# A change to a kernel

A Trainium2 kernel in raw Bass. Each change is traced through the code before it is run; then its result is given, and at the end why.

## The inputs

From the reference program:

~~~python
kernel_name = 'mk_audio_tower_d1_tok_audfeat2048_r4_5f5965'
~~~

The reference program's inputs, by name, type and shape:

~~~text
x: float32 [64, 250, 64]
L0_tok_W: float32 [1024, 512]
L0_tok_b: float32 [512]
L0_tok_g1: float32 [1024]
L0_tok_b1: float32 [1024]
L0_tok_g2: float32 [512]
L0_tok_b2: float32 [512]
L0_attn_Wq: float32 [512, 512]
L0_attn_Wk: float32 [512, 512]
L0_attn_Wv: float32 [512, 512]
L0_attn_Wo: float32 [512, 512]
L0_attn_gamma: float32 [32]
L0_attn_beta: float32 [32]
L0_ffn_gate_w: float32 [64, 512]
L0_ffn_w_gate: float32 [64, 512, 352]
L0_ffn_w_up: float32 [64, 512, 352]
L0_ffn_w_down: float32 [64, 352, 512]
L0_ffn_sw_gate: float32 [512, 704]
L0_ffn_sw_up: float32 [512, 704]
L0_ffn_sw_down: float32 [704, 512]
~~~

## The kernel

This version passes the check below. Parts that the changes do not touch are left out, as marked.

~~~python
from contextlib import ExitStack
import concourse.bass as bass
from concourse import mybir
ALU = mybir.AluOpType
ACT = mybir.ActivationFunctionType
AX = mybir.AxisListType
F32 = mybir.dt.float32
F16 = mybir.dt.float16
U32 = mybir.dt.uint32
P = 128
SEQ = 15
TILE = 8 * SEQ
EPS_TOK, EPS = 1e-6, 1e-5
TOP = 6
CAP = 64
BANK = 512
def build(nc, x, x_cols, w_tok, b_tok, gb1, g2, b2, wq_t, wk_t, wv_t, wo_t, gamma, beta, gate_t,
          w_gate, w_up, w_down, sw_gate, sw_up, sw_down, out):
    TOK, IN = x.shape
    HID = w_tok.shape[1]
    TILES = TOK // TILE
    KI, KH = IN // P, HID // P
    D = gamma.shape[0]
    HEADS = HID // D
    E, _, I = w_gate.shape
    IC = [(c * P, min(P, I - c * P)) for c in range(-(-I // P))]
    SI = sw_gate.shape[1]
    ROW = HID + E
    ALL = TOK + CAP
    EPAIRS = E // 2
    ROUND = 4
# ... lines 32 to 37 left out
    with ctx:
# ... lines 39 to 41 left out
        def sem(name, first=0):
            s = ctx.enter_context(nc.semaphore(name))
            start[name] = first
            return s
        def done(eng, s, n, each=1):
            eng.wait_ge(s, (n + 1) * each + start[s.name])
        def reusable(eng, s, n, depth):
            assert start[s.name] >= depth
            eng.wait_ge(s, n + 1 + start[s.name] - depth)
        def held(eng, s, value, carrier):
            eng.wait_ge(s, value)
            eng.sem_inc(carrier, 1)
        bank = [ctx.enter_context(nc.psum_tensor(f"bank{i}", [P, BANK], F32)) for i in range(8)]
# ... lines 55 to 58 left out
        logits = sb("logits", [TILE, TILES, E])
        ident = sb("ident", [P, P])
        FULL = I // P
# ... lines 62 to 73 left out
        RING = 2 * GU + WD
# ... lines 75 to 77 left out
        wt = wmem[:, 0:KI * HID].rearrange("p (c n) -> p c n", c=KI)
# ... lines 79 to 81 left out
        wq, wk, wv, wo = (attn_w(i) for i in range(4))
        assert KH * SI <= KI * HID and KH * SI + 2 * len(HC) * HID <= 3 * KH * HID
        swg = wmem[:, 0:KH * SI].rearrange("p (c n) -> p c n", c=KH)
        swu = wmem[:, KI * HID:KI * HID + KH * SI].rearrange("p (c n) -> p c n", c=KH)
# ... lines 86 to 88 left out
        ring1 = sb("ring1", [P, RING])
# ... lines 90 to 92 left out
        work = sb("work", [P, WORK])
        def carve(part, words):
            a = work_words[part]
            work_words[part] += words
            assert work_words[part] <= WORK, (part, work_words)
            return work[:, a:a + words]
        xT = carve(0, KI * TILE).rearrange("p (c q) -> p c q", c=KI)
        xin = carve(0, IN).rearrange("p (c q) -> p c q", c=KI)
# ... lines 101 to 104 left out
        qk = carve(0, 2 * HID)
        sq = carve(0, 2 * HID)
        zi = sq[:, 0:KH * TILE]
# ... lines 108 to 117 stand in the diff
        slots = carve(0, TOP * CAP // 2).bitcast(F16).rearrange("p (k s) -> p k s", k=TOP)
        chosen = carve(0, TOP * E // 2).bitcast(F16).rearrange("p (k e) -> p k e", k=TOP)
# ... lines 120 to 129 left out
        xgT = [carve(2, KH * P).rearrange("p (c q) -> p c q", c=KH) for _ in range(2)]
        act = [carve(2, I) for _ in range(2)]
        hT = [carve(2, len(IC) * P).rearrange("p (c q) -> p c q", c=len(IC)) for _ in range(2)]
        ys = [carve(2, HID) for _ in range(ROUND)]
# ... lines 134 to 142 left out
        gam = sb("gam", [P, D])
        nb = sb("nb", [TILE, 4])
        bet = sb("bet", [TILE, D])
        eps_tok = sb("eps_tok", [P, 1])
        eps = sb("eps", [P, 1])
# ... lines 148 to 151 left out
        st_x = sb("st_x", [TILE, 2, 6])
# ... lines 153 to 166 left out
        mask = sb("mask", [TILE, E], F16)
        before = sb("before", [TILE, E], F16)
        upper = sb("upper", [TILE, TILE], F16)
        ones_b = sb("ones_b", [TILE, TILE], F16)
        token_no = sb("token_no", [TILE, 1])
# ... lines 172 to 174 left out
        token = sb("token", [P, EPAIRS])
# ... lines 176 to 182 left out
        xT_in = sem("xT_in")
# ... lines 184 to 188 left out
        w_qk_in = [sem(f"w_qk_in{i}") for i in range(2)]
        w_v_in = sem("w_v_in")
        gam_in = sem("gam_in")
        qk_fold = [sem(f"qk_fold{i}") for i in range(2)]
        bet_ok = sem("bet_ok")
# ... lines 194 to 199 stand in the diff
        consts = sem("consts")
        consts_v = sem("consts_v")
        x_st = sem("x_st"); x_mv = sem("x_mv"); x_sd = sem("x_sd"); x_rs = sem("x_rs")
        h_mm = sem("h_mm", 1)
        h_add = sem("h_add", 1)
        h_st = sem("h_st"); h_mv = sem("h_mv"); h_sd = sem("h_sd"); h_rs = sem("h_rs")
        h_g = sem("h_g"); h_b = sem("h_b")
        a_st = sem("a_st"); a_mv = sem("a_mv"); a_sd = sem("a_sd"); a_rs = sem("a_rs")
        a_nb = sem("a_nb"); r_nb = sem("r_nb")
# ... lines 209 to 211 left out
        qkv_mm = sem("qkv_mm", 3)
# ... lines 213 to 220 left out
        s_sq = sem("s_sq", 4)
        s_ok = sem("s_ok")
        pv_mm = sem("pv_mm", 1)
        z_add = sem("z_add"); z_inv = sem("z_inv")
# ... lines 225 to 233 left out
        lg_ev = sem("lg_ev", 2)
        x2T_ev = sem("x2T_ev", 2)
        sw_in = sem("sw_in")
        zero_out = sem("zero_out")
        rt = sem("rt")
        place_mm = sem("place_mm")
        idx_mm = sem("idx_mm", 1)
        list_add = sem("list_add", 3)
        rt_exp = sem("rt_exp")
# ... lines 243 to 250 left out
        xg_tp = sem("xg_tp", 2)
        xg_ev = sem("xg_ev", 1)
        g_mm = sem("g_mm", 2)
        u_mm = sem("u_mm", 2)
        silu = sem("silu", 2)
        h_ok = sem("h_ok", 1)
        h_tp = sem("h_tp", 2)
        hT_ev = sem("hT_ev", 1)
        y_mm = sem("y_mm", 2)
        y_ev = sem("y_ev", 1)
        added = sem("added")
        added_all = sem("added_all", 4)
        sx_cp = sem("sx_cp")
        sgu_mm = sem("sgu_mm")
        s_silu = sem("s_silu")
        sh_ok = sem("sh_ok")
        sh_tp = sem("sh_tp", 2)
        shT_ev = sem("shT_ev", 1)
        sy_mm = sem("sy_mm", 1)
        sy_ev = sem("sy_ev", 1)
# ... lines 271 to 275 left out
        def tile_rows(a, t, c):
            return a[bass.ds(t * TILE, TILE), :].rearrange("t (c q) -> t c q", c=c)
        def columns_of_x(t):
            return x_cols[bass.ds(t * P, P), :].rearrange("p (c q) -> p c q", c=KI)
        gamma_row = gamma.rearrange("(a d) -> a d", a=1)
# ... lines 281 to 301 left out
        def load_again(sp, slot, pieces, pair, turn_no, freed_by=None):
# ... lines 303 to 315 left out
        def bcast_head(r):
            return r[:, :].unsqueeze(1).to_broadcast([TILE, HEADS, D])
        def per_head(s):
# ... lines 319 to 355 stand in the diff
                    done(sp, h_mm, t + 2)
                    sp.dma_start(xT, columns_of_x(t + 3)).then_inc(xT_in, 16)
                if rows:
                    done(sp, x_mv, t + 3)
                    sp.dma_start(xin[0:TILE], tile_rows(x, t + 4, KI)).then_inc(x_in, 16)
# ... lines 361 to 363 left out
                done(sp, x2_ok, t)
                sp.dma_start(table[bass.ds(t * TILE, TILE), 0:HID].rearrange("t (c q) -> t c q", c=KH),
# ... lines 366 to 371 stand in the diff
                dense_turn(t, True, True)
            dense_turn(TILES - 4, True, False)
            done(sp, h_mm, TILES - 1)
            sp.dma_start(swg, sw_gate.rearrange("(p c) n -> p c n", p=P)).then_inc(sw_in, 16)
# ... lines 376 to 378 left out
            sp.dma_start(swu, sw_up.rearrange("(p c) n -> p c n", p=P)).then_inc(sw_in, 16)
# ... lines 380 to 504 left out
        def _(act_):
# ... lines 506 to 509 left out
            def root(k, before, after, t, e):
                done(act_, before, t)
                nc.scalar.activation(sd[:, k:k + 1], mv[:, k, 1:2], ACT.Sqrt, bias=e[0:TILE, 0:1])\
                    .then_inc(after, 1)
# ... lines 514 to 517 left out
            def v_taken(t):
                done(act_, qkv_mm, 3 * t + 2)
                if not isinstance(t, int) or t:
                    done(act_, pv_mm, t - 1)
                nc.scalar.copy(vv[0:TILE, :], bank[6][0:TILE, :]).then_inc(v_ev, 1)
# ... lines 523 to 535 left out
            def x2_normed(t):
                done(act_, r_nb, t)
                reusable(act_, x2_tp, t, 1)
                if not isinstance(t, int) or t:
                    act_.wait_ge(x2_out, 16 * t)
                nc.scalar.activation(x2[0:TILE], row_of_h(t), ACT.Identity, bias=nb[:, 3:4], scale=rs[:, 3:4])\
                    .then_inc(x2_ok, 1)
# ... lines 543 to 550 left out
            def scores_squared(t, groups):
                for g in groups:
                    done(act_, s_mm, t * KH + g)
                    nc.scalar.activation(att[0:TILE, g, :], score_bank[g][0:TILE, 0:4 * TILE],
                                         ACT.Square, scale=float(D) ** -0.5).then_inc(s_sq, 1)
            def x2_turned(t):
                done(act_, x2_tp, t)
                reusable(act_, lg_mm, t, 1)
                nc.scalar.copy(x2_now, by_chunk(bank[3])).then_inc(x2_ev, 1)
            def x2_kept(t):
# ... lines 561 to 592 stand in the diff
            nc.scalar.activation(warm[:, :], eps[:, :], ACT.Sqrt)
# ... lines 594 to 635 stand in the diff
                nc.scalar.activation(s_a[0:TILE, h, :], bank[5][0:TILE, 0:SH], ACT.Silu).then_inc(s_silu, 1)
            def s_turned(t, h):
# ... lines 638 to 644 left out
                               bank[7][0:SH - full * P, full * TILE:(full + 1) * TILE]).then_inc(shT_ev, 1)
            def s_result(t):
# ... lines 647 to 652 stand in the diff
                first = isinstance(p, int) and r == 0
                if q == ROUND - 1 and not first:
# ... lines 655 to 662 left out
                elif q == 1:
                    s_turned(r, 0)
# ... lines 665 to 678 stand in the diff
                for q in range(ROUND):
# ... lines 680 to 683 left out
        def _(v):
            for s in (h_add, qk_v, q_ev, o_ok, list_add, h_ok, hT_ev):
                v.sem_inc(s, start[s.name])
            nc.vector.memset(eps_tok[:, :], EPS_TOK)
            nc.vector.memset(eps[:, :], EPS)
# ... lines 689 to 697 stand in the diff
                nc.vector.bn_aggr(mv[:, 0, :], st_x[:, :, :].rearrange("p a b -> p (a b)")).then_inc(x_mv, 1)
# ... lines 699 to 704 left out
            def inverse(k, t, s_sd, s_rs):
                done(v, s_sd, t)
                nc.vector.reciprocal(rs[:, k:k + 1], sd[:, k:k + 1]).then_inc(s_rs, 1)
                done(v, s_rs, t)
# ... lines 709 to 717 left out
            def token_row(t):
                done(v, h_mm, t)
                row = H[:, bass.ds(t, 1), :]
                nc.vector.scalar_tensor_tensor(row, bank[2][0:TILE, :].unsqueeze(1), rs[:, 0:1],
                                               b_row[0:TILE, :].unsqueeze(1), ALU.mult, ALU.add).then_inc(h_add, 1)
            def token_stats(t):
                norm_stats(1, t, h_add, h_st, h_mv)
# ... lines 725 to 733 left out
            def scale_and_bias(k, t, s_sd, s_rs, s_nb):
                inverse(k, t, s_sd, s_rs)
                nc.vector.tensor_scalar(nb[:, k:k + 1], mv[:, k, 0:1], rs[:, k:k + 1], -1.0, ALU.mult, ALU.mult)\
                    .then_inc(s_nb, 1)
            def a_stats(t):
                norm_stats(2, t, h_b, a_st, a_mv)
                scale_and_bias(2, t, a_sd, a_rs, a_nb)
            def q_turned(t):
                done(v, qk_tp, 2 * t)
                reusable(v, s_mm, 4 * t + 3, 4)
                nc.vector.tensor_copy(qT, bank[0][:, 0:4 * TILE].rearrange("p (g q) -> p g q", g=KH)).then_inc(q_ev, 1)
            def divided(t):
                done(v, pv_mm, t)
                reusable(v, o_ok, t, 1)
                nc.vector.tensor_scalar(zi, bank[0][:, 0:4 * TILE], EPS, None, ALU.add).then_inc(z_add, 1)
# ... lines 749 to 751 left out
                reusable(v, o_mm, t, 1)
# ... lines 753 to 759 stand in the diff
                    bank[4 + b][0:TILE, :].rearrange("p (h d) -> p h d", d=D),
                    bcast_head(bet), ALU.add).then_inc(qk_g, 1)
            def heads_folded(i, steps):
                w = (wq, wk)[i].rearrange("p c (h d) -> p (c h) d", d=D)
                if 0 in steps:
                    v.wait_ge(gam_in, 16)
                    v.wait_ge(w_qk_in[i], 16)
                    nc.vector.tensor_tensor(w, w, gam[:, :].unsqueeze(1).to_broadcast([P, KH * HEADS, D]), ALU.mult)\
                        .then_inc(qk_fold[i], 1)
# ... lines 769 to 774 stand in the diff
            def beta_centred():
                v.wait_ge(rows_in, 64)
                nc.vector.tensor_reduce(hvar[:, 0:1], bet[:, :], AX.X, ALU.add).then_inc(bet_ok, 1)
                v.wait_ge(bet_ok, 1)
                nc.vector.tensor_scalar(hvar[:, 0:1], hvar[:, 0:1], 1.0 / D, None, ALU.mult).then_inc(bet_ok, 1)
# ... lines 780 to 782 left out
            def qk_variance(t):
                done(v, qk_sq, 2 * t + 1)
                nc.vector.tensor_reduce(hvar[:, :], heads(sq), AX.X, ALU.add).then_inc(qk_v, 1)
            def qk_scaled(t):
                done(v, qk_sd, t)
                nc.vector.reciprocal(hsd[:, :], hsd[:, :]).then_inc(qk_r, 1)
                done(v, qk_r, t)
                nc.vector.tensor_tensor(heads(qk), heads(qk), per_head(hsd[:, :]), ALU.mult).then_inc(qk_ok, 1)
            def residual(t):
                done(v, o_mm, t)
                row = H[:, bass.ds(t, 1), :]
                nc.vector.tensor_tensor(row, bank[3][0:TILE, :].unsqueeze(1), row, ALU.add).then_inc(r_add, 1)
                norm_stats(3, t, r_add, r_st, r_mv)
            def routed(t, n):
                return RT_STEPS * t + n
            def route_mask(t):
# ... lines 799 to 811 left out
                v.wait_ge(rt, routed(t, 6))
                reusable(v, idx_mm, t, 1)
                nc.vector.tensor_tensor(chosen[0:TILE], expert_no[:, :].unsqueeze(1).to_broadcast([TILE, TOP, E]),
                                        bestf[:, 0:TOP].unsqueeze(2).to_broadcast([TILE, TOP, E]), ALU.is_equal)\
                    .then_inc(rt, 1)
                v.wait_ge(rt, routed(t, 7))
                nc.vector.tensor_reduce(mask[:, :], chosen[0:TILE].rearrange("p k e -> p e k"), AX.X, ALU.max)\
                    .then_inc(rt, 1)
# ... lines 820 to 839 stand in the diff
            def s_gated(t, h):
# ... lines 841 to 876 stand in the diff
                nc.vector.memset(out_half[CAP * h:CAP * h + CAP, :], float(h * ALL - 1))
            for a in range(2):
                ins = nc.vector.tensor_scalar(row_of[:, a, :], ident[0:2, a:a + 1].to_broadcast([2, P]),
# ... lines 880 to 926 stand in the diff
                .then_inc(ls, 1)
            v.wait_ge(ls, 1)
            nc.vector.tensor_tensor(row_f[:, :], row_f[:, :], token[:, :], ALU.add).then_inc(ls, 1)
            v.wait_ge(ls, 2)
            nc.vector.tensor_scalar(row_in[:, :], row_f[:, :], -1.0, None, ALU.add)
            nc.vector.tensor_scalar(row_out[:, :], row_f[:, :], out_half[:, 0:1], None, ALU.add).then_inc(ls, 1)
# ... lines 933 to 960 left out
            def expert_turn(q, p, r):
# ... lines 962 to 965 left out
                if q < 2 and (looped or r > 0):
                    s_gated(r, q)
                if q == 1 and (looped or 0 < r < TILES - 1):
# ... lines 969 to 975 stand in the diff
                expert_turn(q, q, 0)
            with v.Fori(1, ROUNDS - 2) as r:
# ... lines 978 to 982 left out
        def _(pe):
# ... lines 984 to 987 left out
            def turned(b, of, n=KH):
                for c in range(n):
                    ins = pe.transpose(b[:, c * TILE:(c + 1) * TILE], of[0:TILE, c, :], id_t)
                return ins
            def product(b, of, w, n=KH, cols=HID):
                for c in range(n):
                    ins = pe.matmul(b[0:TILE, 0:cols], of[:, c, :], w[:, c, :], start=(c == 0), stop=(c == n - 1))
# ... lines 995 to 1006 stand in the diff
            def a_columns(t):
                done(pe, a_ok, t)
                if not isinstance(t, int) or t >= 2:
                    done(pe, r_add, t - 2)
                elif t:
                    done(pe, a_ev, t - 1)
                turned(bank[3], a_n).then_inc(a_tp, 1)
            def routed(t, n):
# ... lines 1015 to 1029 stand in the diff
            def qkv(t, parts):
                if 0 in parts:
                    done(pe, a_ev, t)
                    reusable(pe, s_sq, t * KH + 3, 4)
                for b in parts:
# ... lines 1035 to 1037 left out
                        else:
                            pe.wait_ge(w_v_in, 16)
# ... lines 1040 to 1047 stand in the diff
                done(pe, q_ev, t)
                done(pe, k_ev, t)
                done(pe, v_ev, t)
                for g in range(KH):
                    for j in range(4):
                        rows = slice(D * j, D * j + D)
                        ins = pe.matmul(score_bank[j][0:TILE, g * TILE:(g + 1) * TILE], kT[rows, g, :],
                                        qT[rows, g, :], start=True, stop=True, skip_group_check=True,
                                        tile_position=(D * j, 0))
                        if g == KH - 1:
# ... lines 1058 to 1063 stand in the diff
                    for b in range(KH):
                        h = 4 * b + j
                        rhs = att[0:TILE, j, b * TILE:(b + 1) * TILE]
                        pe.matmul(bank[7][D * b:D * b + D, cols], vv[0:TILE, h * D:(h + 1) * D], rhs,
                                  start=(j == 0), stop=True, skip_group_check=True, tile_position=(0, D * b))
                        ins = pe.matmul(bank[0][D * b:D * b + D, cols], ones[:, :], rhs,
# ... lines 1070 to 1079 stand in the diff
                if not isinstance(t, int) or t + 2 < TILES:
                    done(pe, a_ev, t + 2)
                turned(bank[3], x2).then_inc(x2_tp, 1)
            def gate_logits(t):
# ... lines 1084 to 1100 stand in the diff
                for c, (a, w) in enumerate(HC):
                    ins = pe.transpose(bank[7][0:w, c * TILE:(c + 1) * TILE], s_a[0:TILE, h, a:a + w], id_t)
                ins.then_inc(sh_tp, 1)
            def s_down(t, h):
                done(pe, shT_ev, 2 * t + h)
                for c, (a, w) in enumerate(HC):
                    k = h * len(HC) + c
                    ins = pe.matmul(bank[5][0:TILE, :], s_hT[0:w, k, :], swd[0:w, k, :],
# ... lines 1109 to 1143 stand in the diff
                ins = pe.matmul(bank[2][0:2, :], gb[:, c, :], wt[:, c, :], start=(c == 0), stop=(c == KI - 1))
            ins.then_inc(sums_mm, 1)
            done(pe, sums_ev, 0)
            done(pe, row_ok, 0)
# ... lines 1148 to 1169 stand in the diff
                for c in range(KH):
                    ins = pe.transpose(bank[2][:, c * P:(c + 1) * P], xg[q][:, c * P:(c + 1) * P], ident[:, :])
                ins.then_inc(xg_tp, 1)
# ... lines 1173 to 1204 left out
            def expert_turn(q, p, r):
# ... lines 1206 to 1215 left out
                if q < ROUND - 1 and (looped or r > 0):
# ... lines 1217 to 1221 left out
                    else:
                        s_inner(r, 1)
                        s_down(r, 0)
                if looped:
# ... lines 1226 to 1240 stand in the diff
                for q in range(ROUND):
                    expert_turn(q, ROUND * r + q, r)
# ... lines 1243 to 1253 left out
    rows = x[:, :n * per, :].reshape(x.shape[0] * n, n_in)
# ... lines 1255 to 1278 left out
~~~

## The check

Each version is built for the chip and then run in the instruction-level simulator with its race detector on. The run must end, and the outputs must be finite and agree with the reference within bounds. A version can fail by a data race, a semaphore race, a deadlock, NaN or inf, wrong values, a read of memory that it has not written, or a refusal by the build. The simulator fills memory that was never written with NaN and refuses most reads of bytes that still belong to an earlier tile.

## Change 1, to the kernel above

~~~diff
--- before.py
+++ after.py
@@ -108,10 +108,13 @@
         sums = sq[0:2, 0:HID]
         row_of = sq[0:2, HID:HID + 2 * P].rearrange("p (a n) -> p a n", a=2)
         head_mean = sq[:, HID + 2 * P:HID + 2 * P + KH * HEADS]
-        att = carve(0, KH * 4 * TILE).rearrange("p (g n) -> p g n", g=KH)
+        att_mem = carve(0, KH * 4 * TILE)
+        att = att_mem.rearrange("p (g n) -> p g n", g=KH)
         vv = carve(0, HID)
         oT = carve(0, KH * TILE).rearrange("p (c q) -> p c q", c=KH)
         x2_now = oT
+        x_first = [xin, qk.rearrange("p (c q) -> p c q", c=KI), att_mem[:, 0:IN].rearrange("p (c q) -> p c q", c=KI)]
+        xT_first = [xT, ring1[:, 0:KI * TILE].rearrange("p (c q) -> p c q", c=KI)]
         b2r = carve(0, HID)
         g2r = carve(0, HID)
         b_row = carve(0, HID)
@@ -194,6 +197,8 @@
         w_o_in = sem("w_o_in")
         small_in = sem("small_in")
         rows_in = sem("rows_in")
+        x_first_in = [sem(f"x_first_in{i}") for i in range(3)]
+        xT_first_in = [sem(f"xT_first_in{i}") for i in range(2)]
         x_in = sem("x_in")
         carry_p = sem("carry_p")
         carry_v = sem("carry_v")
@@ -319,37 +324,38 @@
             return s.unsqueeze(2).to_broadcast([TILE, 2 * HEADS, D])
         RT_MASK, RT_PLACE, RT_ONE_HOT, RT_STEPS = 8, 9, 12, 13
         RT_CHOICE = 3
+        def place_bank(t):
+            return bank[2] if isinstance(t, int) and t + 4 >= TILES else bank[0]
+        def list_bank(t):
+            return bank[4] if isinstance(t, int) and t + 3 >= TILES else bank[7]
         LISTED = 3
         ZEROED = 16 * (2 + ALL // (2 * P))
         block = ctx.enter_context(nc.Block())
         @block.sync
         def _(sp):
-            sp.dma_start(xin[0:TILE], tile_rows(x, 0, KI)).then_inc(x_in, 16)
+            sp.dma_start(xin[0:TILE], tile_rows(x, 0, KI)).then_inc(x_first_in[0], 16)
             sp.dma_start(gb[:, :, :], gb1).then_inc(small_in, 16)
-            sp.dma_start(gam[:, :], gamma_row.to_broadcast([P, D])).then_inc(gam_in, 16)
-            for i, (w, s) in enumerate(((wq, wq_t), (wk, wk_t))):
-                sp.dma_start(w, s.rearrange("(p c) n -> p c n", p=P)).then_inc(w_qk_in[i], 16)
             for c in range(0, KI, 2):
                 sp.dma_start(wt[:, c:c + 2, :], w_tok[c * P:(c + 2) * P, :].rearrange("(c p) n -> p c n", p=P))\
                     .then_inc(w_tok_in[c // 2], 16)
-            sp.dma_start(xT, columns_of_x(0)).then_inc(xT_in, 16)
-            done(sp, x_mv, 0)
-            sp.dma_start(xin[0:TILE], tile_rows(x, 1, KI)).then_inc(x_in, 16)
+            sp.dma_start(xT, columns_of_x(0)).then_inc(xT_first_in[0], 16)
+            sp.dma_start(x_first[1][0:TILE], tile_rows(x, 1, KI)).then_inc(x_first_in[1], 16)
             sp.dma_start(b_row[0:TILE, :], b_tok.to_broadcast([TILE, HID])).then_inc(rows_in, 16)
+            sp.dma_start(gam[:, :], gamma_row.to_broadcast([P, D])).then_inc(gam_in, 16)
+            sp.dma_start(wq, wq_t.rearrange("(p c) n -> p c n", p=P)).then_inc(w_qk_in[0], 16)
+            sp.dma_start(xT_first[1], columns_of_x(1)).then_inc(xT_first_in[1], 16)
             sp.dma_start(g2r[0:TILE, :], g2.to_broadcast([TILE, HID])).then_inc(rows_in, 16)
             sp.dma_start(b2r[0:TILE, :], b2.to_broadcast([TILE, HID])).then_inc(rows_in, 16)
             sp.dma_start(bet[:, :], beta_row.to_broadcast([TILE, D])).then_inc(rows_in, 16)
+            sp.dma_start(wk, wk_t.rearrange("(p c) n -> p c n", p=P)).then_inc(w_qk_in[1], 16)
             sp.dma_start(wv, wv_t.rearrange("(p c) n -> p c n", p=P)).then_inc(w_v_in, 16)
+            sp.dma_start(x_first[2][0:TILE], tile_rows(x, 2, KI)).then_inc(x_first_in[2], 16)
             done(sp, h_mm, 0)
-            sp.dma_start(xT, columns_of_x(1)).then_inc(xT_in, 16)
-            done(sp, x_mv, 1)
-            sp.dma_start(xin[0:TILE], tile_rows(x, 2, KI)).then_inc(x_in, 16)
+            sp.dma_start(xT, columns_of_x(2)).then_inc(xT_in, 16)
+            done(sp, x_mv, 0)
+            sp.dma_start(xin[0:TILE], tile_rows(x, 3, KI)).then_inc(x_in, 16)
             sp.dma_start(wo, wo_t.rearrange("(c p) n -> p c n", p=P)).then_inc(w_o_in, 16)
             sp.dma_start(gt[:, :, :], gate_t.rearrange("(p c) n -> p c n", p=P)).then_inc(w_o_in, 16)
-            done(sp, h_mm, 1)
-            sp.dma_start(xT, columns_of_x(2)).then_inc(xT_in, 16)
-            done(sp, x_mv, 2)
-            sp.dma_start(xin[0:TILE], tile_rows(x, 3, KI)).then_inc(x_in, 16)
             load_pair(sp, 0, 0)
             def dense_turn(t, columns, rows):
                 if columns:
@@ -366,6 +372,7 @@
                              x2[0:TILE]).then_inc(x2_out, 16)
             dense_turn(0, True, True)
             sp.wait_ge(zero_out, ZEROED)
+            done(sp, h_mm, 1)
             load_pair(sp, 1, 1)
             piece(sp, 2, 0, 2)
             with sp.Fori(1, TILES - 4) as t:
@@ -561,32 +568,33 @@
                 nc.scalar.copy(X2T[:, :, bass.ds(t * TILE, TILE)], by_chunk(bank[3])).then_inc(x2T_ev, 1)
             def logits_taken(t):
                 done(act_, lg_mm, t)
+                if not isinstance(t, int) or t:
+                    act_.wait_ge(rt, RT_STEPS * (t - 1) + RT_CHOICE)
                 nc.scalar.copy(logits_now[:, :], bank[3][0:TILE, 0:E]).then_inc(lg_ev, 1)
-            def dense_turn(t, first=False, last=False, columns=True, rows=True):
+            def dense_turn(t, first=False, columns=True, rows=True, more=True):
                 k_turned(t)
+                scores_squared(t, range(KH))
+                if rows:
+                    root(0, x_mv, x_sd, t + 3, eps_tok)
                 if not first:
                     x2_turned(t - 1)
                     x2_kept(t - 1)
-                scores_squared(t, (0,))
-                if not first:
                     logits_taken(t - 1)
-                scores_squared(t, (1, 2, 3))
-                if rows:
-                    root(0, x_mv, x_sd, t + 3, eps_tok)
                 if columns:
                     root(1, h_mv, h_sd, t + 2, eps_tok)
-                if not last:
+                if more:
                     qk_squared(t + 1)
                 if columns:
                     root(2, a_mv, a_sd, t + 2, eps)
-                if not last:
+                if more:
                     qk_root(t + 1)
                 if columns:
                     a_normed(t + 2)
+                if not more:
+                    return
                 root(3, r_mv, r_sd, t, eps)
                 x2_normed(t)
-                if not last:
-                    v_taken(t + 1)
+                v_taken(t + 1)
                 if columns:
                     a_turned(t + 2)
             act_.wait_ge(consts_v, 1)
@@ -594,42 +602,26 @@
             root(0, x_mv, x_sd, 0, eps_tok)
             done(act_, sums_mm, 0)
             nc.scalar.copy(sums[:, :], bank[2][0:2, :]).then_inc(sums_ev, 1)
-            root(0, x_mv, x_sd, 1, eps_tok)
             root(1, h_mv, h_sd, 0, eps_tok)
             root(2, a_mv, a_sd, 0, eps)
             a_normed(0)
             a_turned(0)
+            root(0, x_mv, x_sd, 1, eps_tok)
+            root(1, h_mv, h_sd, 1, eps_tok)
             root(0, x_mv, x_sd, 2, eps_tok)
-            root(1, h_mv, h_sd, 1, eps_tok)
             qk_squared(0)
+            v_taken(0)
             root(2, a_mv, a_sd, 1, eps)
             qk_root(0)
             a_normed(1)
-            v_taken(0)
             a_turned(1)
             dense_turn(0, first=True)
-            with act_.Fori(1, TILES - 3) as t:
+            dense_turn(1)
+            with act_.Fori(2, TILES - 3) as t:
                 dense_turn(t)
             dense_turn(TILES - 3, rows=False)
             dense_turn(TILES - 2, columns=False, rows=False)
-            dense_turn(TILES - 1, last=True, columns=False, rows=False)
-            x2_turned(TILES - 1)
-            x2_kept(TILES - 1)
-            logits_taken(TILES - 1)
-            act_.wait_ge(rt, (TILES - 1) * RT_STEPS + RT_CHOICE)
-            nc.scalar.activation(logits[:, :, :], logits[:, :, :], ACT.Exp).then_inc(rt_exp, 1)
-            def turned(q, pair):
-                done(act_, xg_tp, pair)
-                reusable(act_, u_mm, pair, 2)
-                nc.scalar.copy(xgT[q % 2], bank[2][:, :].rearrange("p (c q) -> p c q", c=KH)).then_inc(xg_ev, 1)
-            def gated(q, pair):
-                done(act_, g_mm, pair)
-                reusable(act_, h_tp, pair, 2)
-                nc.scalar.activation(act[q % 2], bank[0][:, 0:I], ACT.Silu).then_inc(silu, 1)
-            def result(q, pair):
-                done(act_, y_mm, pair)
-                reusable(act_, added_all, pair, ROUND)
-                nc.scalar.copy(ys[q], bank[4][:, :]).then_inc(y_ev, 1)
+            dense_turn(TILES - 1, columns=False, rows=False, more=False)
             def s_gated(t, h):
                 done(act_, sgu_mm, 2 * t + h)
                 reusable(act_, sh_tp, 2 * t + h, 2)
@@ -647,6 +639,30 @@
                 done(act_, sy_mm, t)
                 reusable(act_, s_added, t, 1)
                 nc.scalar.copy(s_y[0:TILE, :], bank[5][0:TILE, :]).then_inc(sy_ev, 1)
+            s_gated(0, 0)
+            root(3, r_mv, r_sd, TILES - 1, eps)
+            x2_normed(TILES - 1)
+            s_turned(0, 0)
+            x2_turned(TILES - 1)
+            x2_kept(TILES - 1)
+            s_gated(0, 1)
+            logits_taken(TILES - 1)
+            act_.wait_ge(rt, (TILES - 1) * RT_STEPS + RT_CHOICE)
+            nc.scalar.activation(logits[:, :, :], logits[:, :, :], ACT.Exp).then_inc(rt_exp, 1)
+            s_turned(0, 1)
+            s_result(0)
+            def turned(q, pair):
+                done(act_, xg_tp, pair)
+                reusable(act_, u_mm, pair, 2)
+                nc.scalar.copy(xgT[q % 2], bank[2][:, :].rearrange("p (c q) -> p c q", c=KH)).then_inc(xg_ev, 1)
+            def gated(q, pair):
+                done(act_, g_mm, pair)
+                reusable(act_, h_tp, pair, 2)
+                nc.scalar.activation(act[q % 2], bank[0][:, 0:I], ACT.Silu).then_inc(silu, 1)
+            def result(q, pair):
+                done(act_, y_mm, pair)
+                reusable(act_, added_all, pair, ROUND)
+                nc.scalar.copy(ys[q], bank[4][:, :]).then_inc(y_ev, 1)
             def expert_turn(q, p, r):
                 if not isinstance(p, int) or p + 1 < EPAIRS:
                     gated(q + 1, p + 1)
@@ -665,14 +681,9 @@
                     s_gated(r, 1)
                 elif q == 2:
                     s_turned(r, 1)
-            s_gated(0, 0)
-            s_turned(0, 0)
-            s_gated(0, 1)
             turned(0, 0)
-            s_turned(0, 1)
             gated(0, 0)
             turned(1, 1)
-            s_result(0)
             for q in range(ROUND):
                 expert_turn(q, q, 0)
             with act_.Fori(1, ROUNDS - 1) as r:
@@ -689,9 +700,13 @@
             nc.vector.memset(ones[:, :], 1.0)
             nc.vector.memset(ones_b[:, :], 1.0).then_inc(consts_v, 1)
             def patch_stats(t):
-                held(v, x_in, 16 * t + 16, carry_v)
+                if isinstance(t, int) and t < 3:
+                    v.wait_ge(x_first_in[t], 16)
+                else:
+                    held(v, x_in, 16 * (t - 3) + 16, carry_v)
+                of = x_first[t] if isinstance(t, int) and t < 3 else xin
                 for b in range(2):
-                    ins = nc.vector.bn_stats(st_x[:, b, :], xin[0:TILE, b * KI // 2:(b + 1) * KI // 2, :]
+                    ins = nc.vector.bn_stats(st_x[:, b, :], of[0:TILE, b * KI // 2:(b + 1) * KI // 2, :]
                                              .rearrange("p c q -> p (c q)"))
                 ins.then_inc(x_st, 1)
                 held(v, x_st, t + 1, carry_v)
@@ -753,7 +768,7 @@
                 nc.vector.tensor_tensor(oT.rearrange("p c q -> p (c q)"), bank[7][:, 0:4 * TILE], zi, ALU.mult)\
                     .then_inc(o_ok, 1)
             def with_beta(t, b):
-                done(v, qkv_mm, 3 * t + b)
+                done(v, qkv_mm, 2 if isinstance(t, int) and t == 0 and b else 3 * t + b)
                 reusable(v, qk_tp, 2 * t + b, 2)
                 nc.vector.tensor_tensor(
                     qk[0:TILE, b * HID:(b + 1) * HID].rearrange("p (h d) -> p h d", d=D),
@@ -769,6 +784,7 @@
                 if 1 in steps:
                     v.wait_ge(qk_fold[i], 1)
                     nc.vector.tensor_reduce(head_mean, w, AX.X, ALU.add).then_inc(qk_fold[i], 1)
+                if 2 in steps:
                     v.wait_ge(qk_fold[i], 2)
                     nc.vector.scalar_tensor_tensor(w, head_mean.unsqueeze(2).to_broadcast([P, KH * HEADS, D]), -1.0 / D, w,
                                                    ALU.mult, ALU.add).then_inc(qk_fold[i], 1)
@@ -820,20 +836,23 @@
             def route_place(t):
                 done(v, place_mm, t)
                 nc.vector.tensor_tensor(placed[0:TILE], chosen[0:TILE],
-                                        bank[3][0:TILE, 0:E].unsqueeze(1).to_broadcast([TILE, TOP, E]), ALU.mult)\
+                                        place_bank(t)[0:TILE, 0:E].unsqueeze(1).to_broadcast([TILE, TOP, E]), ALU.mult)\
                     .then_inc(rt, 1)
                 nc.vector.tensor_tensor(before[:, :], before[:, :], mask[:, :], ALU.add).then_inc(rt, 1)
-                v.wait_ge(rt, routed(t, RT_PLACE))
+            def route_slots(t):
+                held(v, rt, routed(t, RT_PLACE), carry_v)
                 nc.vector.tensor_reduce(chosen_place[:, :], placed[0:TILE], AX.X, ALU.add).then_inc(rt, 1)
-                v.wait_ge(rt, routed(t, RT_PLACE + 2))
+                held(v, rt, routed(t, RT_PLACE + 2), carry_v)
                 for n in range(TOP):
                     ins = nc.vector.tensor_scalar(slots[0:TILE, n, :], expert_no[:, :], chosen_place[:, n:n + 1],
                                                   token_no[:, 0:1], ALU.is_equal, ALU.mult)
                 ins.then_inc(rt, 1)
+                held(v, rt, routed(t, RT_ONE_HOT), carry_v)
+                nc.vector.tensor_scalar(token_no[:, :], token_no[:, :], float(TILE), None, ALU.add).then_inc(rt, 1)
             def route_list(t):
                 done(v, idx_mm, t)
-                nc.vector.tensor_tensor(token[:, :], token[:, :], bank[0][:, 0:EPAIRS], ALU.add).then_inc(list_add, 1)
-                nc.vector.tensor_scalar(token_no[:, :], token_no[:, :], float(TILE), None, ALU.add).then_inc(rt, 1)
+                nc.vector.tensor_tensor(token[:, :], token[:, :], list_bank(t)[:, 0:EPAIRS], ALU.add)\
+                    .then_inc(list_add, 1)
             def columns_of(t):
                 done(v, h_mm, TILES - 1)
                 nc.vector.tensor_copy(s_x, X2T[:, :, bass.ds(t * TILE, TILE)]).then_inc(sx_cp, 1)
@@ -841,36 +860,61 @@
                 done(v, s_silu, 2 * t + h)
                 nc.vector.tensor_tensor(s_a[0:TILE, h, :], s_a[0:TILE, h, :], bank[6][0:TILE, 0:SH], ALU.mult)\
                     .then_inc(sh_ok, 1)
-            def dense_turn(t, first=False, last=False, columns=True, rows=True):
+            def dense_turn(t, rows=True, route=True, lists=True):
                 q_turned(t)
+                if lists:
+                    route_slots(t - 3)
                 if rows:
                     patch_stats(t + 3)
-                if last:
-                    columns_of(0)
-                if not first:
-                    route_mask(t - 1)
-                    route_place(t - 1)
-                if columns:
-                    token_row(t + 2)
-                    token_stats(t + 2)
+                if route:
+                    route_mask(t - 2)
+                if lists:
+                    route_list(t - 3)
+                token_row(t + 2)
+                token_stats(t + 2)
                 if rows:
                     inverse(0, t + 3, x_sd, x_rs)
                 divided(t)
-                if not last:
-                    with_beta(t + 1, 0)
-                if columns:
-                    token_norm(t + 2)
-                if not last:
-                    with_beta(t + 1, 1)
-                if columns:
-                    a_stats(t + 2)
-                if not last:
-                    qk_variance(t + 1)
-                    qk_scaled(t + 1)
+                with_beta(t + 1, 0)
+                token_norm(t + 2)
+                with_beta(t + 1, 1)
+                a_stats(t + 2)
+                if route:
+                    route_place(t - 2)
+                qk_variance(t + 1)
+                qk_scaled(t + 1)
                 residual(t)
                 scale_and_bias(3, t, r_sd, r_rs, r_nb)
-                if not first:
-                    route_list(t - 1)
+            def last_turns():
+                t = TILES - 2
+                q_turned(t)
+                route_slots(t - 3)
+                route_mask(t - 2)
+                route_list(t - 3)
+                divided(t)
+                route_place(t - 2)
+                with_beta(t + 1, 0)
+                route_slots(t - 2)
+                with_beta(t + 1, 1)
+                columns_of(0)
+                qk_variance(t + 1)
+                qk_scaled(t + 1)
+                residual(t)
+                scale_and_bias(3, t, r_sd, r_rs, r_nb)
+                route_list(t - 2)
+                t = TILES - 1
+                q_turned(t)
+                route_mask(t - 2)
+                divided(t)
+                route_place(t - 2)
+                s_gated(0, 0)
+                route_slots(t - 2)
+                route_mask(t - 1)
+                route_list(t - 2)
+                residual(t)
+                scale_and_bias(3, t, r_sd, r_rs, r_nb)
+                route_place(t - 1)
+                route_slots(t - 1)
             patch_stats(0)
             v.wait_ge(consts, 2)
             for h in range(2):
@@ -880,47 +924,51 @@
                                               (1.0 / IN, 1.0)[a], None, ALU.mult)
             ins.then_inc(row_ok, 1)
             inverse(0, 0, x_sd, x_rs)
-            heads_folded(0, (0, 1))
-            patch_stats(1)
-            heads_folded(1, (0,))
             w_folded()
-            beta_centred()
+            heads_folded(0, (0,))
             v.wait_ge(w_fold, KI + 1)
             token_row(0)
             token_stats(0)
+            heads_folded(0, (1,))
             token_norm(0)
             a_stats(0)
+            heads_folded(0, (2,))
+            patch_stats(1)
+            beta_centred()
             inverse(0, 1, x_sd, x_rs)
-            heads_folded(1, (1,))
-            patch_stats(2)
             token_row(1)
             token_stats(1)
-            inverse(0, 2, x_sd, x_rs)
+            heads_folded(1, (0, 1, 2))
             with_beta(0, 0)
+            patch_stats(2)
             token_norm(1)
             with_beta(0, 1)
+            inverse(0, 2, x_sd, x_rs)
             a_stats(1)
             qk_variance(0)
             qk_scaled(0)
             v.wait_ge(consts, 7)
             nc.vector.tensor_scalar(empty_row[CAP:P, :], empty_row[CAP:P, :], float(-CAP), None, ALU.add)
-            dense_turn(0, first=True)
-            with v.Fori(1, TILES - 3) as t:
+            dense_turn(0, route=False, lists=False)
+            dense_turn(1, route=False, lists=False)
+            dense_turn(2, lists=False)
+            with v.Fori(3, TILES - 3) as t:
                 dense_turn(t)
             dense_turn(TILES - 3, rows=False)
-            dense_turn(TILES - 2, columns=False, rows=False)
-            dense_turn(TILES - 1, last=True, columns=False, rows=False)
+            last_turns()
             by_tile = [TILE, TILES, E]
+            s_gated(0, 1)
             route_mask(TILES - 1)
+            route_list(TILES - 2)
+            route_place(TILES - 1)
             v.wait_ge(rt_exp, 1)
             nc.vector.tensor_reduce(rowsum[:, :], logits[:, :, :], AX.X, ALU.add).then_inc(sc, 1)
             v.wait_ge(sc, 1)
             nc.vector.reciprocal(rowsum[:, :], rowsum[:, :]).then_inc(sc, 1)
-            route_place(TILES - 1)
-            s_gated(0, 0)
             v.wait_ge(sc, 2)
             nc.vector.tensor_tensor(logits[:, :, :], logits[:, :, :], rowsum[:, :].unsqueeze(2).to_broadcast(by_tile),
                                     ALU.mult).then_inc(sc, 1)
+            route_slots(TILES - 1)
             route_list(TILES - 1)
             done(v, list_add, TILES - 1)
             nc.vector.tensor_scalar(row_f[:, :], token[:, :], 0.0, empty_row[:, 0:1], ALU.is_equal, ALU.mult)\
@@ -969,7 +1017,6 @@
                     columns_of(r + 1)
             for q in range(ROUND):
                 take_list(q, q)
-            s_gated(0, 1)
             columns_of(1)
             gated(0, 0, 0, True)
             for q in range(ROUND):
@@ -995,12 +1042,16 @@
                 return ins
             def tokens(t, chunks=(0, KI)):
                 if chunks[0] == 0:
-                    pe.wait_ge(xT_in, 16 * t + 16)
+                    if isinstance(t, int) and t < 2:
+                        pe.wait_ge(xT_first_in[t], 16)
+                    else:
+                        pe.wait_ge(xT_in, 16 * (t - 2) + 16)
                     reusable(pe, h_add, t, 1)
                 for c in range(*chunks):
                     if isinstance(t, int) and t == 0:
                         done(pe, w_fold, c)
-                    ins = pe.matmul(bank[2][0:TILE, :], xT[:, c, :], wt[:, c, :], start=(c == 0), stop=(c == KI - 1),
+                    of = xT_first[t] if isinstance(t, int) and t < 2 else xT
+                    ins = pe.matmul(bank[2][0:TILE, :], of[:, c, :], wt[:, c, :], start=(c == 0), stop=(c == KI - 1),
                                     skip_group_check=True)
                 if chunks[1] == KI:
                     ins.then_inc(h_mm, 1)
@@ -1015,15 +1066,24 @@
                 return RT_STEPS * t + n
             def queue_places(t):
                 pe.wait_ge(rt, routed(t, RT_MASK))
-                pe.matmul(bank[3][0:TILE, 0:E], upper[:, :], mask[:, :], start=True, stop=False)
-                pe.matmul(bank[3][0:TILE, 0:E], ones_b[:, :], before[:, :], start=False, stop=True)\
-                    .then_inc(place_mm, 1)
+                if isinstance(t, int) and t + 4 >= TILES:
+                    done(pe, h_add, TILES - 1)
+                else:
+                    done(pe, z_add, t + 2)
+                b = place_bank(t)
+                pe.matmul(b[0:TILE, 0:E], upper[:, :], mask[:, :], start=True, stop=False)
+                pe.matmul(b[0:TILE, 0:E], ones_b[:, :], before[:, :], start=False, stop=True).then_inc(place_mm, 1)
             def slot_lists(t):
                 pe.wait_ge(rt, routed(t, RT_ONE_HOT))
+                if isinstance(t, int) and t + 3 == TILES:
+                    done(pe, s_sq, TILES * KH - 1)
+                if isinstance(t, int) and t + 3 > TILES:
+                    done(pe, list_add, t - 1)
+                b = list_bank(t)
                 by_half = chosen[0:TILE].rearrange("p k (a h) -> p h k a", h=2)
                 for n in range(TOP):
                     for h in range(2):
-                        ins = pe.matmul(bank[0][CAP * h:CAP * h + CAP, 0:EPAIRS], slots[0:TILE, n, :], by_half[:, h, n, :],
+                        ins = pe.matmul(b[CAP * h:CAP * h + CAP, 0:EPAIRS], slots[0:TILE, n, :], by_half[:, h, n, :],
                                         start=(n == 0), stop=(n == TOP - 1), skip_group_check=True,
                                         tile_position=(0, CAP * h))
                 ins.then_inc(idx_mm, 1)
@@ -1040,8 +1100,8 @@
                     product(bank[4 + b], aT, (wq, wk, wv)[b]).then_inc(qkv_mm, 1)
             def qk_columns(t):
                 done(pe, qk_ok, t)
-                if not isinstance(t, int) or t >= 2:
-                    done(pe, list_add, t - 2)
+                if not isinstance(t, int) or t >= 3:
+                    pe.wait_ge(rt, routed(t - 3, RT_PLACE))
                 turned(bank[0], qk[:, 0:HID].rearrange("p (c q) -> p c q", c=KH)).then_inc(qk_tp, 1)
                 turned(bank[1], qk[:, HID:2 * HID].rearrange("p (c q) -> p c q", c=KH)).then_inc(qk_tp, 1)
             def scores(t):
@@ -1058,6 +1118,8 @@
                             ins.then_inc(s_mm, 1)
             def heads_sums(t):
                 reusable(pe, o_ok, t, 1)
+                if not isinstance(t, int) or t >= 3:
+                    done(pe, list_add, t - 3)
                 for j in range(4):
                     done(pe, s_ok, t * KH + j)
                     cols = slice(j * TILE, (j + 1) * TILE)
@@ -1070,10 +1132,10 @@
                                         start=(j == 0), stop=True, skip_group_check=True,
                                         tile_position=(0, D * b))
                 ins.then_inc(pv_mm, 1)
-            def attention_out(t, first=False):
+            def attention_out(t):
                 done(pe, o_ok, t)
-                if not first:
-                    pe.wait_ge(rt, routed(t - 1, RT_PLACE))
+                if not isinstance(t, int) or t:
+                    done(pe, lg_ev, t - 1)
                 product(bank[3], oT, wo).then_inc(o_mm, 1)
             def x2_columns(t):
                 done(pe, x2_ok, t)
@@ -1084,17 +1146,20 @@
                 done(pe, x2_ev, t)
                 done(pe, x2T_ev, t)
                 product(bank[3], x2_now, gt, cols=E).then_inc(lg_mm, 1)
-            def s_gate_up(t, h):
-                if h == 0:
-                    done(pe, sx_cp, t)
-                    reusable(pe, sy_ev, t, 1)
-                else:
-                    done(pe, sh_ok, 2 * t)
-                for b, w in ((5, swg), (6, swu)):
+            def s_gate_up(t, h, parts=(0, 1)):
+                if 0 in parts:
+                    if h == 0:
+                        done(pe, sx_cp, t)
+                        reusable(pe, sy_ev, t, 1)
+                    else:
+                        done(pe, sh_ok, 2 * t)
+                for part in parts:
+                    b, w = ((5, swg), (6, swu))[part]
                     for c in range(KH):
                         ins = pe.matmul(bank[b][0:TILE, 0:SH], s_x[:, c, :], w[:, c, h * SH:(h + 1) * SH],
                                         start=(c == 0), stop=(c == KH - 1))
-                ins.then_inc(sgu_mm, 1)
+                if 1 in parts:
+                    ins.then_inc(sgu_mm, 1)
             def s_inner(t, h):
                 done(pe, sh_ok, 2 * t + h)
                 reusable(pe, shT_ev, 2 * t + h, 1)
@@ -1109,35 +1174,68 @@
                                     start=(k == 0), stop=(k == 2 * len(HC) - 1))
                 if h:
                     ins.then_inc(sy_mm, 1)
-            def dense_turn(t, first=False, last=False, columns=True):
+            def dense_turn(t, first=False, product_too=True, route=True, lists=True):
+                def part(a, b):
+                    if product_too:
+                        tokens(t + 2, (a, b))
                 qk_columns(t)
+                part(0, 2)
+                scores(t)
+                if lists:
+                    slot_lists(t - 3)
+                part(2, 4)
                 if not first:
                     x2_columns(t - 1)
-                scores(t)
+                part(4, 6)
                 if not first:
                     gate_logits(t - 1)
-                if columns:
-                    tokens(t + 2, (0, KI // 2))
-                if not first:
-                    queue_places(t - 1)
-                if columns:
-                    tokens(t + 2, (KI // 2, KI))
+                part(6, KI)
                 heads_sums(t)
-                if not last:
-                    qkv(t + 1, (0, 1))
-                else:
-                    done(pe, s_sq, TILES * KH - 1)
-                    pe.wait_ge(sw_in, 96)
-                    s_gate_up(0, 0)
+                qkv(t + 1, (0, 1))
+                if route:
+                    queue_places(t - 2)
                 if first:
                     pe.wait_ge(w_o_in, 32)
-                attention_out(t, first)
-                if not last:
-                    qkv(t + 1, (2,))
-                if columns:
-                    a_columns(t + 2)
-                if not first:
-                    slot_lists(t - 1)
+                attention_out(t)
+                qkv(t + 1, (2,))
+                a_columns(t + 2)
+            def last_turns():
+                t = TILES - 2
+                qk_columns(t)
+                scores(t)
+                slot_lists(t - 3)
+                x2_columns(t - 1)
+                gate_logits(t - 1)
+                heads_sums(t)
+                qkv(t + 1, (0, 1))
+                queue_places(t - 2)
+                attention_out(t)
+                slot_lists(t - 2)
+                qkv(t + 1, (2,))
+                t = TILES - 1
+                qk_columns(t)
+                scores(t)
+                x2_columns(t - 1)
+                gate_logits(t - 1)
+                heads_sums(t)
+                done(pe, s_sq, TILES * KH - 1)
+                pe.wait_ge(sw_in, 96)
+                s_gate_up(0, 0)
+                queue_places(t - 2)
+                attention_out(t)
+                slot_lists(t - 2)
+                s_inner(0, 0)
+                queue_places(t - 1)
+                s_gate_up(0, 1, (0,))
+                x2_columns(t)
+                s_gate_up(0, 1, (1,))
+                gate_logits(t)
+                slot_lists(t - 1)
+                s_inner(0, 1)
+                s_down(0, 0)
+                queue_places(t)
+                s_down(0, 1)
+                slot_lists(t)
             pe.wait_ge(small_in, 16)
             for c in range(KI):
                 pe.wait_ge(w_tok_in[c // 2], 16)
@@ -1148,22 +1246,21 @@
             for a in range(2):
                 pe.matmul(bank[3 + a][:, :], row_of[:, a, :], sums[:, :], start=True, stop=True).then_inc(rows_mm, 1)
             tokens(0)
-            tokens(1, (0, KI // 2))
+            tokens(1)
             a_columns(0)
             done(pe, w_fold, KI)
             qkv(0, (0,))
-            tokens(1, (KI // 2, KI))
-            qkv(0, (1, 2))
+            qkv(0, (2,))
+            tokens(2, (0, 2))
+            qkv(0, (1,))
+            tokens(2, (2, KI))
             a_columns(1)
-            dense_turn(0, first=True)
-            with pe.Fori(1, TILES - 2) as t:
+            dense_turn(0, first=True, product_too=False, route=False, lists=False)
+            dense_turn(1, route=False, lists=False)
+            dense_turn(2, lists=False)
+            with pe.Fori(3, TILES - 2) as t:
                 dense_turn(t)
-            dense_turn(TILES - 2, columns=False)
-            dense_turn(TILES - 1, last=True, columns=False)
-            x2_columns(TILES - 1)
-            gate_logits(TILES - 1)
-            queue_places(TILES - 1)
-            slot_lists(TILES - 1)
+            last_turns()
             def rows(q, pair, r):
                 pe.wait_ge(xg_in[q], 16 * r + 16)
                 reusable(pe, xg_ev, pair, 1)
@@ -1226,15 +1323,10 @@
                     down(q, p, (q + 1) % 2, 2 * r + (q - 1) // 2)
                 else:
                     down(q, p, *slot_no_of(p))
-            s_inner(0, 0)
-            s_gate_up(0, 1)
             pe.wait_ge(ls, LISTED)
             rows(0, 0, 0)
-            s_inner(0, 1)
             gate_up(0, 0, 0, 0)
             rows(1, 1, 0)
-            s_down(0, 0)
-            s_down(0, 1)
             for q in range(ROUND):
                 expert_turn(q, q, 0)
             with pe.Fori(1, ROUNDS - 1) as r:
~~~

### Trace

1. Inventory, in diff order.
- Aliases: `x_first` = `xin`, `qk`, `att_mem[:, 0:IN]`; `xT_first` = `xT`, `ring1[:, 0:KI*TILE]`. Five new semaphores.
- `place_bank` (0, late 2) and `list_bank` (7, late 4).
- Sync: DMA order; x tiles 0..2 and columns 0..1 get their own semaphores; `done(sp, h_mm, 1)` precedes `load_pair(sp, 1, 1)`.
- Scalar: turn order, a wait in `logits_taken`, shared-expert steps moved forward.
- Vector: `route_slots` split out, routing lagged by 2 and 3 turns, `last_turns`, new preamble.
- Tensor: new waits in `queue_places`, `slot_lists`, `qk_columns`, `heads_sums`, `attention_out`; `s_gate_up` split; `last_turns`.

2. Alias shapes. HID fills a bank, so HID = 512 and KH = 4. The parts (0,2),(2,4),(4,6),(6,KI) and two bn_stats halves fit KI = 8, IN = 1024. `qk` has 2*HID = 1024 words and `att_mem` 4*480 = 1920, so both hold a tile. The `ring1` view takes 960 words.

3. Does a first writer catch the x aliases early? `with_beta(0, 0)` overwrites `qk` after `patch_stats(1)` on Vector, and that function holds on `x_st`, so the reads are complete. `att` is first written by `scores_squared(0)`, which needs `s_mm`, then `q_ev` 0, from a Vector copy behind `patch_stats(2)`. Both are ordered.

4. Is `ring1` free for columns 1? Its reader is `tokens(1)`; the refill follows `done(sp, h_mm, 1)`. Slot 0's and slot 1's addresses and the source of the zero writes are left out. `sp.wait_ge(zero_out, ZEROED)` before slot 1's load shows that the zero source may lie in a ring. The printed lines do not decide which words.

5. Counts for xT and xin. `h_mm` 0 lets columns 2 into `xT` (`xT_in` = 16); `tokens(2)` waits 16*(0)+16 = 16. Sync's turn 0 waits `h_mm` 2 and loads columns 3, value 32; `tokens(3)` waits 32. `x_mv` 0 lets row tile 3 into `xin`; `patch_stats(3)` waits 16, tile 4 waits 32. The last row tile comes from turn TILES-5, the last columns from TILES-4. The counts agree.

6. Preamble order. Tensor issues q, v, k for tile 0, so `qkv_mm` rises in that order. `with_beta(0,1)` waits for index 2, the third product, which is k. `v_taken(0)` also waits index 2. `tokens(2, (0,2))` needs `token_row(1)`, which needs `x_sd` 1; Scalar gives that after `a_turned(0)`, whose inputs `a_columns(0)` and `a_stats(0)` come earlier. `heads_folded(1)` stands before `with_beta(0,0)`, so the k product can run. No cycle.

7. `head_mean` lies in `sq`, words 768 on. Can `qk_squared(0)` overwrite it during the fold? `with_beta(0,1)` follows the k product, which needs the folded `wk`; the exact wait is at the left-out lines 1035 to 1037. The fold is also earlier in Vector's queue. The squares follow `with_beta`.

8. Routing counter. Mask 8, placed 9, before 10, `chosen_place` 11, slots 12, `token_no` 13. Vector issues place(t-2) in turn t and slots of that tile in the next turn before mask(t-1), so no tile's increments interleave. `last_turns` gives slots T-5, mask/place/slots T-4, the same for T-3, then T-2; those of T-1 follow after it. The order is kept.

9. Reuse of `chosen` and `slots`. `route_mask(t-2)` keeps `reusable(v, idx_mm, t, 1)`, so lists(t-3) have finished. Tensor reaches `slot_lists(t-3)` after scores(t), needing q_turned(t), which Vector issued first. At turn 3 this is tile 0 and `idx_mm` must be 2 with start 1. No deadlock.

10. Bank 0. `queue_places(t-2)` waits `done(pe, z_add, t)`, so the normalizer was read. The next `qk_columns(t+1)` waits `routed(t-2, RT_PLACE)`, the end of the placement read. Closed from both sides.

11. Bank 7. Lists(t-3) come after `attention_out(t-1)` had waited `o_ok` t-1, so `divided` has read it; `heads_sums(t)` waits `list_add` t-3. In the tail lists(T-4) follow `o_ok` T-2, and `heads_sums(T-1)` waits `list_add` T-4. The members of `score_bank` are left out; `heads_sums` writing bank 7 at j = 0 while later groups are pending suggests that 7 is not among them.

12. Late banks. place_bank(T-4) is 2 and waits `h_add` T-1; later uses follow the mask count, which Vector issues after the earlier placement read. list_bank(T-3) is 4 and waits `s_sq` TILES*KH-1; T-2 and T-1 wait for the preceding `list_add`. `s_inner` then has bank 7 alone. Builder ints and loop values agree: the loop's last placement is T-5, `bank[0]` on both engines.

13. Bank 3. Placement left it, so the old `RT_PLACE` wait went. `attention_out(t)` now waits `lg_ev` t-1; `a_columns(t+2)` waits `r_add` t; `x2_columns` waits `x2_ok` and `a_ev`. Each Scalar or Vector read is waited for.

14. `logits_now` has one copy and routing lags. Would tile t-1's logits overwrite tile t-2's? `logits_taken(t-1)` waits RT_STEPS*(t-2)+3. At t = 2 that is 3, given by `route_mask(0)` in Vector's turn 2, which needs only `lg_ev` 0. At step 3 the same constant releases the Exp over `logits`, so that step covers the copy. No cycle.

15. Tail for deadlock. Vector `s_gated(0,0)` needs Scalar's Silu, after `logits_taken(T-2)`, which needs mask(T-3), already issued. Tensor `s_inner(0,0)`, then places(T-2) after mask(T-2); mask(T-2) needs lists(T-3), which stand before. `x2_columns(T-1)` needs `residual(T-1)`, issued before Vector's place(T-2). Scalar's Exp needs step 3 of mask(T-1); step 7 of that mask needs lists(T-2), before `s_inner(0,1)`. `s_down(0,1)` needs `s_turned(0,1)` after Exp. All advance.

16. Banks 5 and 6 in the split `s_gate_up(0,1)`. Part 0 waits `sh_ok` 0, which implies that Silu read bank 5 and the product read bank 6. `s_down(0,0)` writes bank 5 after `s_inner(0,1)` waited `sh_ok` 1. Closed.

17. `columns_of(0)` is one turn earlier; `done(v, h_mm, TILES-1)` stays, which matches an alias on `xT`. Where `s_a` and its transposed copy lie is left out; the gate product runs only after `heads_sums(T-1)`, so `att` and `vv` are read by then.

18. Weighing. Every printed bank and semaphore chain closes. The riskiest access is the unguarded DMA into `ring1`: its reuse is closed by `done(sp, h_mm, 1)`, but a zero source in the same words would be a race that the printed lines cannot show. The forecast is a pass.

Verdict before the run: it passes the check (chance of passing: 70 in 100).

### Result

The version passed the check. It also gave the right result on a Trainium2 chip.

## Why change 1 passed

A near version failed with a data race:

~~~text
RaceCondition: Single-core race (core 0)
READ(work) without proper synchronization with prior op WRITE(work) which is DVE instruction #459, but this READ is only synchronized with DVE instructions through #458.
Prior Instruction I-2412 : DVE TensorTensor wait:S[s_silu]>=R[DVE_tmp_2409] out=[dt.float32@work_set+480:[[11712, 120], [1, 352]]] in=[dt.float32@work_set+480:[[11712, 120], [1, 352]], dt.float32@bank6_set:[[512, 120], [1, 352]]] op=AluOpType.mult  update:S[sh_ok]++1
[cut]
~~~

From that version to this one:

~~~diff
--- before.py
+++ after.py
@@ -1018,5 +1018,4 @@
             for q in range(ROUND):
                 take_list(q, q)
-            s_gated(0, 1)
             columns_of(1)
             gated(0, 0, 0, True)
~~~

The easy place to break is the relocated shared-expert work. `s_gated` multiplies `s_a` in place and adds one to `sh_ok`, so each half must be gated exactly once. The change issues `s_gated(0, 0)` in Vector's `last_turns`, and `s_gated(0, 1)` just before `route_mask(TILES - 1)`. It also deletes the old `s_gated(0, 1)` after the `take_list` loop. After these calls `sh_ok` is 2, and Tensor's `done(pe, sh_ok, 2 * t + h)` in `s_inner` matches its half.

The near version kept the old call. Its `s_silu` wait was already met, so half 1 was multiplied again and `sh_ok` reached 3. `s_inner(1, 0)` waits for exactly 3, so it could read half 0 before `s_gated(1, 0)` wrote it. The message fits: a read of `work` is ordered only through #458, while the write is #459, an in-place `mult` with a register-valued `s_silu` wait that updates `sh_ok`, hence a looped call. The reader is likely Tensor's transpose of `s_a`; the message does not name it. The deciding rule, one increment per counted wait, comes from the code; the message shows only that the read's ordering ends one Vector instruction before that write, and its numbers do not count `sh_ok`.

The trace in hindsight. The forecast was right. Steps 15 and 16 carried the shared-expert tail, but they followed only order and banks. No step counted the calls of `s_gated(0, 1)` across the move, although the removed line is printed; `sh_ok` is 2 before the first expert turn, and 3 with the old call kept. That risk was left open. Step 4 rested on left-out lines for the zero source and ring slots, step 11 on the left-out `score_bank`, step 17 on the left-out place of `s_a`. For this build the pass settles those doubts in the simulator, and the chip run gave right results.

To carry over. When a change moves a call that updates a buffer in place and increments a counted semaphore, check that the old call is gone, and recount the semaphore up to the first loop trip that waits on it.
